# A change to a kernel

A Trainium2 kernel in raw Bass. Each change is traced through the code before it is run; then its result is given, and at the end why.

## The inputs

From the reference program:

~~~python
kernel_name = 'mk_conv_preact_d2_conv_nhwc256_r2_291665'
_drawn_inputs = setup_inputs
def setup_inputs(seed: int=0):
    np.random.seed(seed)
    _w = jnp.asarray
    def _rec_inputs():
        import jax
        import jax.numpy as jnp
        _gk = jax.random.key(seed)
        x = 7.22e-05 + 1 * jax.random.normal(jax.random.fold_in(_gk, 1), (32, 32, 32, 128), jnp.float32)
        return x
    x = _rec_inputs()
    def _L0_conv_setup():
        import jax, jax.numpy as jnp
        import numpy as np
        B, V, H, CIN, S = (32, 32, 32, 128, 128)
        key = jax.random.key(seed)
        k1, k2 = jax.random.split(key)
        x = jax.random.normal(k1, (B, V, H, CIN), dtype=jnp.float32)
        accumulators = jax.random.uniform(k2, (V, H, CIN, S), dtype=jnp.float32, minval=0.1, maxval=1.1)
        return {'x': x, 'accumulators': accumulators}
    _L0_conv_all = _L0_conv_setup()
    _L0_conv_in = {k: v for k, v in _L0_conv_all.items() if k in ('accumulators',)}
    del _L0_conv_all
    def _L1_conv_setup():
        import jax, jax.numpy as jnp
        import numpy as np
        NEG_SLOPE = 0.01
        LN_EPS = 1e-05
        L2_EPS = 1e-12
        key = jax.random.key(seed)
        ks = jax.random.split(key, 8)
        B, T, N, C = (16, 32, 32, 128)
        local_feat = jax.random.normal(ks[0], (B, T, N, C), dtype=jnp.float32)
        global_feat = jax.random.normal(ks[1], (B, C), dtype=jnp.float32)
        pos = jax.random.normal(ks[2], (B, T * N, 3), dtype=jnp.float32)
        adj_w = jax.random.normal(ks[3], (C, C), dtype=jnp.float32) * (1.0 / np.sqrt(C))
        affine_w = jax.random.normal(ks[4], (C, C), dtype=jnp.float32) * np.sqrt(2.0 / C)
        affine_b = jnp.zeros((C,), dtype=jnp.float32)
        ln_g = jnp.ones((C,), dtype=jnp.float32)
        ln_b = jnp.zeros((C,), dtype=jnp.float32)
        return {'local_feat': local_feat, 'global_feat': global_feat, 'pos': pos, 'adj_w': adj_w, 'affine_w': affine_w, 'affine_b': affine_b, 'ln_g': ln_g, 'ln_b': ln_b}
    _L1_conv_all = _L1_conv_setup()
    _L1_conv_in = {k: v for k, v in _L1_conv_all.items() if k in ('global_feat', 'pos', 'adj_w', 'affine_w', 'affine_b', 'ln_g', 'ln_b')}
    del _L1_conv_all
    return {'x': x, 'L0_conv_accumulators': _L0_conv_in['accumulators'], 'L1_conv_global_feat': _L1_conv_in['global_feat'], 'L1_conv_pos': _L1_conv_in['pos'], 'L1_conv_adj_w': _L1_conv_in['adj_w'], 'L1_conv_affine_w': _L1_conv_in['affine_w'], 'L1_conv_affine_b': _L1_conv_in['affine_b'], 'L1_conv_ln_g': _L1_conv_in['ln_g'], 'L1_conv_ln_b': _L1_conv_in['ln_b']}
def setup_inputs(seed=0):
    import zlib
    import numpy as np
    out = dict(_drawn_inputs(seed))
    spreads = {'L1_conv_affine_b': (0.0, 0.1), 'L1_conv_ln_g': (1.0, 0.2), 'L1_conv_ln_b': (0.0, 0.1)}
    factors = {}
    for name, (base, spread) in spreads.items():
        noise = np.random.default_rng([zlib.crc32(name.encode()), seed]).standard_normal(out[name].shape)
        drawn = base * np.exp(spread * noise) if base else spread * noise
        out[name] = jnp.asarray(drawn.astype(out[name].dtype))
    for name, factor in factors.items():
        out[name] = (out[name] * factor).astype(out[name].dtype)
    return out
~~~

## The kernel

This version passes the check below. Parts that the changes do not touch are left out, as marked.

~~~python
from contextlib import ExitStack
import concourse.bass as bass
import numpy as np
from concourse import mybir
F32 = mybir.dt.float32
F32R = mybir.dt.float32r
I32 = mybir.dt.int32
ALU = mybir.AluOpType
ACT = mybir.ActivationFunctionType
AX = mybir.AxisListType
P = 128
B = 32
NPOS = 1024
C = 128
G = 32
GC = C // G
GN_EPS, LN_EPS, NORM_MIN, SLOPE, SHARP = 1e-5, 1e-5, 1e-12, 0.01, 5.0
# ... lines 18 to 29 left out
NS = 12
TT = NPOS // P
HW = NPOS // 2
HT = TT // 2
# ... lines 34 to 39 stand in the diff
def casts_before(g):
    return (g // UN) * len(CAST) + sum(k < g % UN for k in CAST)
def build(nc, x, acc, adj_w, aff_w, aff_b, ln_g, ln_b, out):
    ctx = ExitStack()
    with ctx:
        def sem(name):
            return ctx.enter_context(nc.semaphore(name))
        def sb(name, shape, dt=F32, c=ctx):
            return c.enter_context(nc.sbuf_tensor(name, shape, dt))
        X = sb("X", [P, B, NPOS])
        ident = sb("ident", [P, P])
        Ac = sb("Ac", [P, C])
        b1 = sb("b1", [P, C])
        Bm = sb("Bm", [P, C])
        Dm = sb("Dm", [P, 32])
        ones = sb("ones", [P, 32])
# ... lines 56 to 61 stand in the diff
        l0 = ExitStack()
        Wt = sb("Wt", [P, WS, CP, C], c=l0)
        LL = sb("LL", [P, 2, 2, CJ * C], c=l0)
# ... lines 65 to 72 left out
        squares = sb("squares", [P, C], c=tmp)
# ... lines 74 to 84 left out
        tmp.close()
# ... lines 86 to 103 stand in the diff
        qy = sb("qy", [P, QH], c=l1)
        qa = sb("qa", [P, QH], c=l1)
# ... lines 106 to 111 stand in the diff
        SETUP = PS[:, 7, :]
        SL = [PS[:, i, :] for i in range(RING)]
        OO = [PS[:, i, :] for i in (4, 5)]
        W0, W1 = PS[:, 6, :], PS[:, 7, :]
        params_loaded = sem("params_loaded")
        consts_made = sem("consts_made")
        setup_steps = sem("setup_steps")
# ... lines 119 to 125 left out
        stat_steps = sem("stat_steps")
# ... lines 127 to 130 left out
        logs_ready = sem("logs_ready")
# ... lines 132 to 137 stand in the diff
        n2_clamped = sem("n2_clamped")
# ... lines 139 to 141 left out
        nT_ready = sem("nT_ready")
        nTh_ready = sem("nTh_ready")
        nTl_ready = sem("nTl_ready")
        queries_made = sem("queries_made")
# ... lines 146 to 152 stand in the diff
        weights_ready = sem("weights_ready")
        weights_cast = sem("weights_cast")
# ... lines 155 to 167 stand in the diff
        stored = sem("stored")
        g_pe = sem("g_pe")
        g_act = sem("g_act")
        g_dve = sem("g_dve")
# ... lines 172 to 174 left out
        def half(e):
# ... lines 176 to 181 stand in the diff
        GD_PREP, GA_PREP, GP_PREP = 18, 3, 5
        GD_FIN, GA_FIN, GP_FIN = 9, 2, 2
        GD = GD_PREP + TT * GD_TILE + 2 * GD_FIN
        GA = GA_PREP + TT * GA_TILE + 2 * GA_FIN
# ... lines 186 to 188 left out
        def _(sp):
# ... lines 190 to 197 left out
            for ch in range(NCH):
                if ch >= WS:
# ... lines 200 to 227 stand in the diff
                    sp.wait_ge(g_dve, b * GD + 5)
                    for q in range(Q):
                        sp.dma_start(SQ[:, q * QR:(q + 1) * QR], broadcast(n2y[32 * q:32 * q + 1, :])).then_inc(g_dma, 16)
# ... lines 231 to 247 left out
        def _(pool):
# ... lines 249 to 272 left out
            def difference(c):
                pool.wait_ge(logs_ready, c + 1)
                pool.tensor_tensor(LL[:, c % 2, 0, :], LL[:, c % 2, 0, :], LL[:, c % 2, 1, :], ALU.subtract)\
                    .then_inc(diff_ready, 1)
# ... lines 277 to 311 stand in the diff
                attention()
            with pool.Else():
                pool.wait_ge(stat_steps, 2 * NS)
        @block.scalar
        def _(act):
# ... lines 317 to 324 left out
            def exps(g, images):
                for b in images:
                    act.activation(ET[:, g % 2, b, :], X[:, b, g * GP:(g + 1) * GP], ACT.Exp,
                                   bias=NB[:, b:b + 1], scale=RS[:, b:b + 1]).then_inc(exps_ready, 1)
# ... lines 329 to 338 left out
            for c in range(NCH):
# ... lines 340 to 343 left out
                    exps(g + 1, range(i * per, (i + 1) * per))
# ... lines 345 to 354 stand in the diff
                act.activation(n2a[:, :], n2x[:, :], ACT.Ln).then_inc(n2_roots, 1)
                act.wait_ge(n2_roots, 2 * b + 1)
                if b:
                    act.wait_ge(rn_loaded, 64 * b)
# ... lines 359 to 376 stand in the diff
                sl = SL[g % RING]
                act.wait_ge(logits_ready, g + 1)
                if k not in CAST:
                    if g >= RING:
                        act.wait_ge(attended, g - RING + 1)
                    act.activation(Ph[:, g % RING, :], sl, ACT.Exp, scale=SHARP)
                act.activation(sl, sl, ACT.Exp, scale=SHARP).then_inc(weights_ready, 1)
# ... lines 384 to 440 stand in the diff
                        act.wait_ge(g_pe, p + (at + 1))
                        act.activation(qa[:, :], W1[:, 0:QH], ACT.Ln).then_inc(g_act, 1)
                        act.wait_ge(g_act, a + (GA_PREP + TT * GA_TILE + e * GA_FIN + 1))
                        act.activation(qy[:, :], qa[:, :], ACT.Exp, scale=-0.5).then_inc(g_act, 1)
# ... lines 445 to 451 left out
        def _(dve):
# ... lines 453 to 462 left out
            dve.tensor_copy(Ac[:, :], SETUP[:, 0:C]).then_inc(setup_steps, 1)
            dve.tensor_copy(b1[:, :], SETUP[:, C:2 * C]).then_inc(setup_steps, 1)
# ... lines 465 to 470 stand in the diff
            def piece(turn, m, b):
                w = NPOS // PIECES[turn]
                return dve.bn_stats(st[:, b, m, :], X[:, b, m * w:(m + 1) * w])
# ... lines 474 to 531 left out
                done = piece(1, PIECES[1] - 1, b)
# ... lines 533 to 547 stand in the diff
                                         op1=ALU.mult).then_inc(n2_steps, 1)
# ... lines 549 to 551 left out
                dve.scalar_tensor_tensor(out=n2y[:, :], in0=n2a[:, :], scalar=1.5, in1=n2y[:, :], op0=ALU.add,
                                         op1=ALU.mult).then_inc(n2_steps, 1)
            def queries_lower(b, e):
# ... lines 555 to 568 stand in the diff
                dve.wait_ge(weights_ready, g + 1)
                if g >= RING:
                    dve.wait_ge(attended, g - RING + 1)
# ... lines 572 to 574 left out
                dve.tensor_tensor(Pl[:, r, :], SL[r], Ph[:, r, :].bitcast(F32), ALU.subtract)\
# ... lines 576 to 647 stand in the diff
                    dve.wait_ge(g_act, a + 3)
                    dve.scalar_tensor_tensor(out=n2a[:, :], in0=n2x[:, :], scalar=-0.5, in1=n2y[:, :], op0=ALU.mult,
# ... lines 650 to 652 left out
                    step(4)
# ... lines 654 to 664 stand in the diff
                        dve.tensor_copy(uTh[:, e, :], w).then_inc(g_dve, 1)
                        step(9 + 2 * e)
                        dve.tensor_tensor(uTl[:, e, :], w, uTh[:, e, :].bitcast(F32), ALU.subtract).then_inc(g_dve, 1)
# ... lines 668 to 677 left out
                    for t in range(TT):
                        at, pt = GD_PREP + t * GD_TILE, GP_PREP + t * GP_TILE
                        dve.wait_ge(g_pe, p + (pt + 1))
                        dve.reduce_max(gmx[:, :], PS[:, 0:2, :].rearrange("p a c -> p (a c)"), AX.X).then_inc(g_dve, 1)
# ... lines 682 to 688 stand in the diff
                        if e:
                            dve.wait_ge(g_dma, b * GM + 16 * (2 * Q + 1))
                        dve.tensor_copy(Op[:, :], OO[e]).then_inc(g_dve, 1)
# ... lines 692 to 707 left out
                        dve.scalar_tensor_tensor(out=F[:, :], in0=F[:, :], scalar=SLOPE, in1=F[:, :], op0=ALU.mult,
                                                 op1=ALU.max).then_inc(g_dve, 1)
# ... lines 710 to 720 stand in the diff
                general()
        @block.tensor
        def _(pe):
# ... lines 724 to 758 left out
            def transposes(c):
# ... lines 760 to 763 left out
                for j in range(CJ):
                    last = pe.transpose(TR[u][:, j * C:(j + 1) * C], LL[:, u, 0, j * C:(j + 1) * C], ident[:, :])
# ... lines 766 to 774 left out
            def three(out_, lh, ll, rh, rl, start=True, stop=True):
# ... lines 776 to 789 stand in the diff
                for t in range(HT):
                    last = pe.matmul(w[:, t * C:(t + 1) * C], z[:, (e * HT + t) * C:(e * HT + t + 1) * C], Ac[:, :],
                                     start=True, stop=True)
                return last
# ... lines 794 to 819 stand in the diff
                if m == 0:
                    pe.wait_ge(uTl_ready, 2 * b + e + 1)
# ... lines 822 to 825 left out
                three(SL[g % RING], nTh[:, b % 2, t], nTl[:, b % 2, t], uTh[:, u, :], uTl[:, u, :])\
                    .then_inc(logits_ready, 1)
            def attend(g):
# ... lines 829 to 890 stand in the diff
# ... lines 891 to 894 left out
                        for i in (0, 1):
                            last = three(SL[i], uTh[:, e, n], uTl[:, e, n], nTh[:, 0, half(i)], nTl[:, 0, half(i)])
                        last.then_inc(g_pe, 1)
                        pe.wait_ge(g_act, a + (GA_PREP + t + 1))
                        if t:
# ... lines 900 to 911 stand in the diff
                        last.then_inc(g_pe, 1)
# ... lines 913 to 919 stand in the diff
# ... lines 920 to 945 left out
~~~

## The check

Each version is built for the chip and then run in the instruction-level simulator with its race detector on. The run must end, and the outputs must be finite and agree with the reference within bounds. A version can fail by a data race, a semaphore race, a deadlock, NaN or inf, wrong values, a read of memory that it has not written, or a refusal by the build. The simulator fills memory that was never written with NaN and refuses most reads of bytes that still belong to an earlier tile.

## Change 1, to the kernel above

~~~diff
--- before.py
+++ after.py
@@ -34,6 +34,9 @@
 UN = 2 * TT
 RING = 4
 LAG = 4
+PAIRS = 3
+AWAY = 5
+BACK = 9
 CAST = (3, 7, 11, 14)
 QR = NPOS // Q
 QH = HW // Q
@@ -56,6 +59,7 @@
         Whi = sb("Whi", [P, C], F32R)
         Wlo = sb("Wlo", [P, C], F32R)
         lbc = sb("lbc", [P, 1])
+        lb01 = sb("lb01", [P, 1])
         RS = sb("RS", [P, B])
         NB = sb("NB", [P, B])
         flag = sb("flag", [1, 1], I32)
@@ -86,18 +90,17 @@
         ET = sb("ET", [P, 2, B, GP], c=l0)
         l0.close()
         l1 = ExitStack()
-        ZB = sb("ZB", [P, 2, NPOS], c=l1)
+        ZB = sb("ZB", [P, NPOS], c=l1)
         SQ = sb("SQ", [P, NPOS], c=l1)
         nTh = sb("nTh", [P, 2, NPOS], F32R, l1)
         nTl = sb("nTl", [P, 2, NPOS], F32R, l1)
         uTh = sb("uTh", [P, 3, HW], F32R, l1)
         uTl = sb("uTl", [P, 3, HW], F32R, l1)
-        hh = sb("hh", [P, 3, HT, C], F32R, l1)
-        hl = sb("hl", [P, 3, HT, C], F32R, l1)
+        hh = sb("hh", [P, 4, HT, C], F32R, l1)
+        hl = sb("hl", [P, 4, HT, C], F32R, l1)
         Ph = sb("Ph", [P, RING, HW], F32R, l1)
         Pl = sb("Pl", [P, RING, HW], F32R, l1)
-        Op = sb("Op", [P, HW], c=l1)
-        F = sb("F", [P, HW], c=l1)
+        OpF = sb("OpF", [P, 2, HW], c=l1)
         n2x = sb("n2x", [P, QR], c=l1)
         n2y = sb("n2y", [P, QR], c=l1)
         n2a = sb("n2a", [P, QR], c=l1)
@@ -106,6 +109,13 @@
         gmx = sb("gmx", [P, 1], c=l1)
         gnm = sb("gnm", [P, 1], c=l1)
         l1.close()
+        room = [X[:, B - AWAY + i, :] for i in range(AWAY)]
+        ZT = [ZB[:, :], room[0]]
+        pairs = [OpF[:, :, :]] + [r.rearrange("p (t c) -> p t c", t=2) for r in room[1:PAIRS]]
+        hf = room[3].rearrange("p (e c) -> p e c", e=2)
+        qys = [qy[:, :], room[4][:, 0:QH]]
+        Op, F = OpF[:, 0, :], OpF[:, 1, :]
+        GT = OpF[:, :, :].rearrange("p t c -> p (t c)")
         PS = ctx.enter_context(nc.psum_tensor("PS", [P, 8, 512], F32))
         TR = [PS[:, i, :] for i in (4, 5)]
         MISC = PS[:, 6, :]
@@ -132,6 +142,8 @@
         diff_ready = sem("diff_ready")
         transposed = sem("transposed")
         x_added = sem("x_added")
+        spilled = [sem(f"spilled{i}") for i in range(AWAY)]
+        returned = sem("returned")
         z_ready = sem("z_ready")
         sq_ready = sem("sq_ready")
         n2_made = sem("n2_made")
@@ -146,7 +158,7 @@
         uTh_ready = sem("uTh_ready")
         uTl_ready = sem("uTl_ready")
         values_made = sem("values_made")
-        biased = sem("biased")
+        hf_ready = sem("hf_ready")
         hh_ready = sem("hh_ready")
         hl_ready = sem("hl_ready")
         logits_ready = sem("logits_ready")
@@ -155,13 +167,12 @@
         weights_split = sem("weights_split")
         attended = sem("attended")
         output_taken = sem("output_taken")
-        osq_ready = sem("osq_ready")
         q_made = sem("q_made")
         q_roots = sem("q_roots")
         q_steps = sem("q_steps")
-        rq_loaded = sem("rq_loaded")
+        rq_loaded = [sem(f"rq_loaded{e}") for e in (0, 1)]
+        output_scaled = sem("output_scaled")
         y_made = sem("y_made")
-        y_scaled = sem("y_scaled")
         y_shifted = sem("y_shifted")
         leaky_done = sem("leaky_done")
         residual_added = sem("residual_added")
@@ -176,6 +187,14 @@
             return slice(e * HW, (e + 1) * HW)
         def uslot(b, e):
             return e * (1 + b % 2)
+        def hslot(b, e):
+            return 2 * (b % 2) + e
+        def place(b):
+            return b if b < B - AWAY else b - (B - AWAY)
+        def out_of(n):
+            return pairs[n % PAIRS][:, 0, :]
+        def fac_of(n):
+            return pairs[n % PAIRS][:, 1, :]
         def broadcast(row):
             return row.unsqueeze(1).broadcast_to([1, P, row.shape[-1]])
         GD_TILE, GA_TILE, GP_TILE = 3, 1, 3
@@ -200,28 +219,43 @@
                     sp.wait_ge(products_ready, ch - WS + 1)
                 sp.dma_start(Wt[:, ch % WS, :, :], acc[ch, :, :].rearrange("k (i s) -> k i s", s=C))\
                     .then_inc(weights_loaded[ch % WS], 16)
+            def spill(i):
+                sp.dma_start(out[B - AWAY + i, :, :], room[i]).then_inc(spilled[i], 16)
             def load_rn(b):
                 sp.wait_ge(n2_steps, 3 * (b + 1))
+                if b:
+                    sp.wait_ge(nTl_ready, b)
                 for q in range(Q):
                     sp.dma_start(SQ[:, q * QR:(q + 1) * QR], broadcast(n2y[32 * q:32 * q + 1, :])).then_inc(rn_loaded, 16)
             def load_rq(b, e):
-                sp.wait_ge(q_steps, 3 * (2 * b + e + 1))
+                n = 2 * b + e
+                sp.wait_ge(q_steps, 3 * (n + 1))
                 for q in range(Q):
-                    sp.dma_start(F[:, q * QH:(q + 1) * QH], broadcast(qy[32 * q:32 * q + 1, :])).then_inc(rq_loaded, 16)
+                    sp.dma_start(fac_of(n)[:, q * QH:(q + 1) * QH],
+                                 broadcast(qys[e][32 * q:32 * q + 1, :])).then_inc(rq_loaded[e], 16)
             def store(b, e):
                 sp.wait_ge(residual_added, 2 * b + e + 1)
-                sp.dma_start(out[b, :, half(e)], X[:, b, half(e)]).then_inc(stored, 16)
+                sp.dma_start(out[b, :, half(e)], X[:, place(b), half(e)]).then_inc(stored, 16)
+            def bring_back(i):
+                sp.dma_start(X[:, i, :], out[B - AWAY + i, :, :]).then_inc(returned, 16)
             def attention():
-                for b in range(-2, B + 1):
-                    if b >= 1:
-                        store(b - 1, 0)
+                sp.wait_ge(stat_steps, 2 * NS)
+                for i in range(AWAY):
+                    spill(i)
+                for b in range(-2, B + 2):
+                    if b >= 2:
+                        store(b - 2, 0)
+                        store(b - 2, 1)
+                    if b == BACK:
+                        sp.wait_ge(stored, 16 * 2 * (BACK - 1))
+                        for i in range(AWAY):
+                            sp.wait_ge(spilled[i], 16)
+                            bring_back(i)
+                    if 1 <= b <= B:
+                        load_rq(b - 1, 0)
                         load_rq(b - 1, 1)
                     if b + 2 < B:
                         load_rn(b + 2)
-                    if b >= 1:
-                        store(b - 1, 1)
-                    if 0 <= b < B:
-                        load_rq(b, 0)
                 sp.wait_ge(stored, 16 * 2 * B)
             def general():
                 with sp.Fori(0, B) as b:
@@ -277,35 +311,43 @@
             for c in range(NCH):
                 difference(c)
             def unit_tokens(b):
-                if b:
-                    pool.wait_ge(values_made, 2 * b)
                 pool.wait_ge(z_ready, b + 1)
                 pool.wait_ge(rn_loaded, 64 * (b + 1))
-                pool.tensor_tensor(ZB[:, (b - 1) % 2, :], ZB[:, b % 2, :], SQ[:, :], ALU.mult).then_inc(nT_ready, 1)
+                pool.tensor_tensor(SQ[:, :], ZT[b % 2], SQ[:, :], ALU.mult).then_inc(nT_ready, 1)
             def tokens_lower(b):
                 pool.wait_ge(nTh_ready, b + 1)
-                pool.tensor_tensor(nTl[:, b % 2, :], ZB[:, (b - 1) % 2, :], nTh[:, b % 2, :].bitcast(F32),
+                pool.tensor_tensor(nTl[:, b % 2, :], SQ[:, :], nTh[:, b % 2, :].bitcast(F32),
                                    ALU.subtract).then_inc(nTl_ready, 1)
-            def output_squares(b, e):
-                pool.wait_ge(output_taken, 2 * b + e + 1)
-                if 2 * b + e:
-                    pool.wait_ge(residual_added, 2 * b + e)
-                pool.tensor_tensor(F[:, :], Op[:, :], Op[:, :], ALU.mult).then_inc(osq_ready, 1)
+            def values_lower(b, e):
+                pool.wait_ge(hh_ready, 2 * b + e + 1)
+                s = hslot(b, e)
+                pool.tensor_tensor(hl[:, s, :, :].rearrange("p t c -> p (t c)"), hf[:, e, :],
+                                   hh[:, s, :, :].rearrange("p t c -> p (t c)").bitcast(F32), ALU.subtract)\
+                    .then_inc(hl_ready, 1)
+            def scale_output(b, e):
+                n = 2 * b + e
+                pool.wait_ge(rq_loaded[e], 64 * (b + 1))
+                pool.tensor_tensor(fac_of(n), out_of(n), fac_of(n), ALU.mult).then_inc(output_scaled, 1)
             def add_residual(b, e):
-                pool.wait_ge(leaky_done, 2 * b + e + 1)
-                xv = X[:, b, half(e)]
-                pool.tensor_tensor(xv, xv, F[:, :], ALU.add).then_inc(residual_added, 1)
+                n = 2 * b + e
+                pool.wait_ge(leaky_done, n + 1)
+                xv = X[:, place(b), half(e)]
+                pool.tensor_tensor(xv, xv, out_of(n), ALU.add).then_inc(residual_added, 1)
             def attention():
-                for b in range(-1, B + 1):
+                for b in range(-1, B + 2):
+                    if b >= 2:
+                        add_residual(b - 2, 0)
                     if b + 1 < B:
                         unit_tokens(b + 1)
+                    if b >= 2:
+                        add_residual(b - 2, 1)
+                    if b + 1 < B:
+                        values_lower(b + 1, 0)
                         tokens_lower(b + 1)
-                    if b >= 1:
-                        add_residual(b - 1, 0)
-                        output_squares(b - 1, 1)
-                        add_residual(b - 1, 1)
-                    if 0 <= b < B:
-                        output_squares(b, 0)
+                        values_lower(b + 1, 1)
+                    if 1 <= b <= B:
+                        scale_output(b - 1, 0)
+                        scale_output(b - 1, 1)
             pool.wait_ge(flag_ready, 1)
             bounded = pool.value_load(flag[0:1, 0:1], min_val=0, max_val=1)
             with pool.If(bounded == 1):
@@ -345,10 +387,16 @@
                 logs(c)
             roots(1)
             def token_squares(b):
-                act.wait_ge(stat_steps, 2 * NS)
-                if b:
-                    act.wait_ge(nT_ready, b)
-                act.activation(SQ[:, :], X[:, b, :], ACT.Square, bias=NB[:, b:b + 1], scale=RS[:, b:b + 1])\
+                if b < 2:
+                    act.wait_ge(stat_steps, 2 * NS)
+                    if b:
+                        act.wait_ge(spilled[0], 16)
+                else:
+                    act.wait_ge(nT_ready, b - 1)
+                    act.wait_ge(values_made, 2 * (b - 1))
+                if b == B - AWAY:
+                    act.wait_ge(returned, 16 * AWAY)
+                act.activation(ZT[b % 2], X[:, place(b), :], ACT.Square, bias=NB[:, b:b + 1], scale=RS[:, b:b + 1])\
                     .then_inc(sq_ready, 1)
             def norm_roots(b):
                 act.wait_ge(n2_clamped, b + 1)
@@ -359,18 +407,17 @@
                 act.activation(n2y[:, :], n2a[:, :], ACT.Exp, scale=-0.5).then_inc(n2_roots, 1)
             def tokens_upper(b):
                 act.wait_ge(nT_ready, b + 1)
-                act.activation(nTh[:, b % 2, :], ZB[:, (b - 1) % 2, :], ACT.Copy).then_inc(nTh_ready, 1)
+                act.activation(nTh[:, b % 2, :], SQ[:, :], ACT.Copy).then_inc(nTh_ready, 1)
             def queries_upper(b, e):
-                n = 2 * b + e + 1
-                act.wait_ge(queries_made, n)
+                act.wait_ge(queries_made, 2 * b + e + 1)
                 if b and e == 0:
                     act.wait_ge(logits_ready, UN * (b - 1) + TT)
                 act.activation(uTh[:, uslot(b, e), :], W0, ACT.Copy).then_inc(uTh_ready, 1)
             def values_upper(b, e):
-                act.wait_ge(biased, 2 * b + e + 1)
-                if b and e == 0:
-                    act.wait_ge(attended, UN * (b - 1) + TT + HT)
-                act.activation(hh[:, uslot(b, e), :, :], W0.rearrange("p (t c) -> p t c", c=C), ACT.Copy)\
+                act.wait_ge(hf_ready, 2 * b + e + 1)
+                if b >= 2:
+                    act.wait_ge(attended, UN * (b - 2) + TT + HT * (e + 1))
+                act.activation(hh[:, hslot(b, e), :, :].rearrange("p t c -> p (t c)"), hf[:, e, :], ACT.Copy)\
                     .then_inc(hh_ready, 1)
             def weights(b, k):
                 g = UN * b + k
@@ -384,57 +431,73 @@
             def take_output(b, e):
                 n = 2 * b + e
                 act.wait_ge(attended, UN * b + (e + 1) * TT)
-                if n:
-                    act.wait_ge(y_made, n)
-                act.activation(Op[:, :], OO[e], ACT.Copy).then_inc(output_taken, 1)
+                if n >= PAIRS:
+                    act.wait_ge(residual_added, n - PAIRS + 1)
+                elif n:
+                    act.wait_ge(spilled[n], 16)
+                act.activation(out_of(n), OO[e], ACT.Copy).then_inc(output_taken, 1)
+                act.activation(fac_of(n), OO[e], ACT.Square).then_inc(output_taken, 1)
             def deviation_roots(b, e):
                 n = 2 * b + e
                 act.wait_ge(q_made, n + 1)
-                act.activation(qa[:, :], W1[:, 0:QH], ACT.Ln).then_inc(q_roots, 1)
+                if n:
+                    act.wait_ge(q_steps, 3 * n)
+                act.activation(qa[:, :], (W0, W1)[e][:, 0:QH], ACT.Ln).then_inc(q_roots, 1)
                 act.wait_ge(q_roots, 2 * n + 1)
-                if n:
-                    act.wait_ge(rq_loaded, 64 * n)
-                act.activation(qy[:, :], qa[:, :], ACT.Exp, scale=-0.5).then_inc(q_roots, 1)
+                if b:
+                    act.wait_ge(rq_loaded[e], 64 * b)
+                elif e:
+                    act.wait_ge(spilled[4], 16)
+                act.activation(qys[e], qa[:, :], ACT.Exp, scale=-0.5).then_inc(q_roots, 1)
+            def shift_rows(b, e):
+                n = 2 * b + e
+                act.wait_ge(y_made, n + 1)
+                act.activation(out_of(n), (W1, W0)[e], ACT.Identity, bias=lb01[:, :], scale=SLOPE).then_inc(y_shifted, 1)
             def attention():
-                for b in range(-2, B + 1):
+                for b in range(-2, B + 2):
                     for k in range(UN):
                         if 0 <= b < B:
                             weights(b, k)
-                        if k == 1 and 0 <= b < B:
-                            values_upper(b, 1)
-                        if k == 4 and b >= 1:
-                            take_output(b - 1, 1)
-                        if k == 4 and 0 <= b + 1 < B:
-                            tokens_upper(b + 1)
-                        if k == 5 and b + 2 < B:
-                            token_squares(b + 2)
-                        if k == 7 and b >= 1:
+                        if k == 0 and b >= 2:
+                            shift_rows(b - 2, 1)
+                        if k == 1 and 0 <= b + 1 < B:
+                            values_upper(b + 1, 0)
+                        if k == 3:
+                            if 1 <= b <= B:
+                                take_output(b - 1, 1)
+                                deviation_roots(b - 1, 0)
+                            if 0 <= b + 1 < B:
+                                tokens_upper(b + 1)
+                        if k == 4:
+                            if 0 <= b + 1 < B:
+                                values_upper(b + 1, 1)
+                            if b + 2 < B:
+                                token_squares(b + 2)
+                        if k == 7 and b + 2 < B:
+                            norm_roots(b + 2)
+                        if k == 7 and 1 <= b <= B:
                             deviation_roots(b - 1, 1)
-                        if k == 8 and b + 2 < B:
-                            norm_roots(b + 2)
                         if k == 9 and 0 <= b + 1 < B:
                             queries_upper(b + 1, 0)
-                        if k == 11 and 0 <= b + 1 < B:
+                        if k == 12 and 0 <= b + 1 < B:
                             queries_upper(b + 1, 1)
                         if k == 12 and 0 <= b < B:
                             take_output(b, 0)
-                        if k == 15 and 0 <= b < B:
-                            deviation_roots(b, 0)
-                        if k == 15 and 0 <= b + 1 < B:
-                            values_upper(b + 1, 0)
+                        if k == 13 and 1 <= b <= B:
+                            shift_rows(b - 1, 0)
             def general():
                 act.wait_ge(stat_steps, 2 * NS)
                 with act.Fori(0, B) as b:
                     d, p, a = b * GD, b * GPE, b * GA
                     act.wait_ge(g_dve, d + 1)
-                    act.activation(SQ[:, :], ZB[:, 0, :], ACT.Square).then_inc(g_act, 1)
+                    act.activation(SQ[:, :], ZB[:, :], ACT.Square).then_inc(g_act, 1)
                     act.wait_ge(g_dve, d + 2)
                     act.activation(n2a[:, :], n2x[:, :], ACT.Ln).then_inc(g_act, 1)
                     act.wait_ge(g_act, a + 2)
                     act.activation(n2y[:, :], n2a[:, :], ACT.Exp, scale=-0.5).then_inc(g_act, 1)
                     for t in range(TT):
                         act.wait_ge(g_dve, d + (GD_PREP + t * GD_TILE + 2))
-                        act.activation(ZB[:, 0, :], PS[:, 0:2, :].rearrange("p a c -> p (a c)"), ACT.Exp,
+                        act.activation(ZB[:, :], PS[:, 0:2, :].rearrange("p a c -> p (a c)"), ACT.Exp,
                                        bias=gnm[:, :], scale=SHARP).then_inc(g_act, 1)
                     for e in (0, 1):
                         at = GP_PREP + TT * GP_TILE + e * GP_FIN
@@ -465,6 +528,7 @@
             dve.wait_ge(setup_steps, 8)
             dve.memset(Ac[:, C - 1:C], 0.0).then_inc(setup_steps, 1)
             dve.memset(b1[:, C - 1:C], 1.0).then_inc(setup_steps, 1)
+            dve.tensor_scalar(lb01[:, :], lbc[:, :], SLOPE, None, ALU.mult).then_inc(setup_steps, 1)
             dve.wait_ge(bound_summed, 1)
             dve.tensor_scalar(flag[0:1, 0:1], SETUP[0:1, 3 * C:3 * C + 1], SHARP**4, LIMIT**4, ALU.mult, ALU.is_le)\
                 .then_inc(flag_ready, 1)
@@ -533,15 +597,12 @@
             done.then_inc(stat_pieces, 1)
             statistics(1)
             def tokens(b):
-                if b:
-                    dve.wait_ge(nTl_ready, b)
-                else:
-                    dve.wait_ge(stat_steps, 2 * NS)
-                dve.tensor_scalar(ZB[:, b % 2, :], X[:, b, :], RS[:, b:b + 1], NB[:, b:b + 1], ALU.mult, ALU.add)\
+                dve.wait_ge(n2_made, b + 1)
+                dve.tensor_scalar(ZT[b % 2], X[:, place(b), :], RS[:, b:b + 1], NB[:, b:b + 1], ALU.mult, ALU.add)\
                     .then_inc(z_ready, 1)
             def clamp(b):
                 dve.wait_ge(n2_made, b + 1)
-                dve.tensor_scalar(n2x[:, :], W1[:, 0:QR], NORM_MIN**2, None, ALU.max).then_inc(n2_clamped, 1)
+                dve.tensor_scalar(n2x[:, :], W0[:, 0:QR], NORM_MIN**2, None, ALU.max).then_inc(n2_clamped, 1)
             def inverse_norms(b):
                 dve.wait_ge(n2_roots, 2 * b + 2)
                 dve.scalar_tensor_tensor(out=n2a[:, :], in0=n2x[:, :], scalar=-0.5, in1=n2y[:, :], op0=ALU.mult,
@@ -555,14 +616,14 @@
                 dve.wait_ge(uTh_ready, 2 * b + e + 1)
                 dve.tensor_tensor(uTl[:, uslot(b, e), :], W0, uTh[:, uslot(b, e), :].bitcast(F32), ALU.subtract)\
                     .then_inc(uTl_ready, 1)
-            def values_bias(b, e):
+            def values_full(b, e):
                 dve.wait_ge(values_made, 2 * b + e + 1)
-                v = W0.rearrange("p (t c) -> p t c", c=C)
-                dve.tensor_tensor(v, v, b1[:, :].unsqueeze(1).broadcast_to([P, HT, C]), ALU.add).then_inc(biased, 1)
-            def values_lower(b, e):
-                dve.wait_ge(hh_ready, 2 * b + e + 1)
-                dve.tensor_tensor(hl[:, uslot(b, e), :, :], W0.rearrange("p (t c) -> p t c", c=C),
-                                  hh[:, uslot(b, e), :, :].bitcast(F32), ALU.subtract).then_inc(hl_ready, 1)
+                if b:
+                    dve.wait_ge(hl_ready, 2 * (b - 1) + e + 1)
+                elif e == 0:
+                    dve.wait_ge(spilled[3], 16)
+                dve.tensor_tensor(hf[:, e, :].rearrange("p (t c) -> p t c", c=C), W1.rearrange("p (t c) -> p t c", c=C),
+                                  b1[:, :].unsqueeze(1).broadcast_to([P, HT, C]), ALU.add).then_inc(hf_ready, 1)
             def weights(b, k):
                 g = UN * b + k
                 r = g % RING
@@ -576,72 +637,53 @@
                     .then_inc(weights_split, 1)
             def inverse_deviations(b, e):
                 n = 2 * b + e
+                y = qys[e]
                 dve.wait_ge(q_roots, 2 * n + 2)
-                dve.scalar_tensor_tensor(out=qa[:, :], in0=W1[:, 0:QH], scalar=-0.5, in1=qy[:, :], op0=ALU.mult,
+                dve.scalar_tensor_tensor(out=qa[:, :], in0=(W0, W1)[e][:, 0:QH], scalar=-0.5, in1=y, op0=ALU.mult,
                                          op1=ALU.mult).then_inc(q_steps, 1)
                 dve.wait_ge(q_steps, 3 * n + 1)
-                dve.tensor_tensor(qa[:, :], qa[:, :], qy[:, :], ALU.mult).then_inc(q_steps, 1)
+                dve.tensor_tensor(qa[:, :], qa[:, :], y, ALU.mult).then_inc(q_steps, 1)
                 dve.wait_ge(q_steps, 3 * n + 2)
-                dve.scalar_tensor_tensor(out=qy[:, :], in0=qa[:, :], scalar=1.5, in1=qy[:, :], op0=ALU.add,
+                dve.scalar_tensor_tensor(out=y, in0=qa[:, :], scalar=1.5, in1=y, op0=ALU.add,
                                          op1=ALU.mult).then_inc(q_steps, 1)
-            def scale_rows(b, e):
-                n = 2 * b + e
-                dve.wait_ge(y_made, n + 1)
-                dve.wait_ge(rq_loaded, 64 * (n + 1))
-                dve.tensor_tensor(F[:, :], W1, F[:, :], ALU.mult).then_inc(y_scaled, 1)
-            def shift_rows(b, e):
-                n = 2 * b + e
-                dve.wait_ge(y_scaled, n + 1)
-                dve.tensor_scalar(F[:, :], F[:, :], lbc[:, :], None, ALU.add).then_inc(y_shifted, 1)
             def leaky(b, e):
                 n = 2 * b + e
                 dve.wait_ge(y_shifted, n + 1)
-                dve.scalar_tensor_tensor(out=F[:, :], in0=F[:, :], scalar=SLOPE, in1=F[:, :], op0=ALU.mult,
+                dve.scalar_tensor_tensor(out=out_of(n), in0=(W1, W0)[e], scalar=lbc[:, :], in1=out_of(n), op0=ALU.add,
                                          op1=ALU.max).then_inc(leaky_done, 1)
             def attention():
-                for b in range(-2, B + 1):
+                for b in range(-2, B + 2):
                     for k in range(UN):
                         if 0 <= b < B:
                             weights(b, k)
-                        if k == 0 and 0 <= b < B:
-                            values_lower(b, 0)
-                        if k == 1 and 0 <= b < B:
-                            values_bias(b, 1)
-                        if k == 2 and 0 <= b < B:
-                            values_lower(b, 1)
-                        if k == 3 and b >= 1:
-                            scale_rows(b - 1, 0)
-                            shift_rows(b - 1, 0)
-                        if k == 4 and b >= 1:
-                            leaky(b - 1, 0)
-                        if k == 7 and b >= 1:
+                        if k == 0 and 0 <= b + 1 < B:
+                            values_full(b + 1, 0)
+                        if k == 0 and b >= 2:
+                            leaky(b - 2, 1)
+                        if k == 3 and 0 <= b + 1 < B:
+                            values_full(b + 1, 1)
+                        if k == 4 and 1 <= b <= B:
+                            inverse_deviations(b - 1, 0)
+                        if k == 6 and b + 2 < B:
+                            clamp(b + 2)
+                            tokens(b + 2)
+                        if k == 7 and 1 <= b <= B:
                             inverse_deviations(b - 1, 1)
-                        if k == 7 and b + 2 < B:
-                            if b > -2:
-                                tokens(b + 2)
-                            clamp(b + 2)
                         if k == 8 and b + 2 < B:
                             inverse_norms(b + 2)
                         if k == 9 and 0 <= b + 1 < B:
                             queries_lower(b + 1, 0)
-                        if k == 11 and 0 <= b + 1 < B:
+                        if k == 12 and 0 <= b + 1 < B:
                             queries_lower(b + 1, 1)
-                        if k == 11 and b >= 1:
-                            scale_rows(b - 1, 1)
-                            shift_rows(b - 1, 1)
-                        if k == 12 and b >= 1:
-                            leaky(b - 1, 1)
-                        if k == 14 and 0 <= b + 1 < B:
-                            values_bias(b + 1, 0)
-                        if k == 15 and 0 <= b < B:
-                            inverse_deviations(b, 0)
+                        if k == 13 and 1 <= b <= B:
+                            leaky(b - 1, 0)
             def general():
                 with dve.Fori(0, B) as b:
                     d, p, a = b * GD, b * GPE, b * GA
                     xb = X[:, bass.ds(b, 1), :].rearrange("c o n -> c (o n)")
                     def step(i):
                         dve.wait_ge(g_dve, d + i)
-                    dve.tensor_scalar(ZB[:, 0, :], xb, RS[:, bass.ds(b, 1)], NB[:, bass.ds(b, 1)], ALU.mult, ALU.add)\
+                    dve.tensor_scalar(ZB[:, :], xb, RS[:, bass.ds(b, 1)], NB[:, bass.ds(b, 1)], ALU.mult, ALU.add)\
                         .then_inc(g_dve, 1)
                     dve.wait_ge(g_pe, p + 1)
                     dve.tensor_scalar(n2x[:, :], W1[:, 0:QR], NORM_MIN**2, None, ALU.max).then_inc(g_dve, 1)
@@ -654,11 +696,11 @@
                     dve.scalar_tensor_tensor(out=n2y[:, :], in0=n2a[:, :], scalar=1.5, in1=n2y[:, :], op0=ALU.add,
                                              op1=ALU.mult).then_inc(g_dve, 1)
                     dve.wait_ge(g_dma, b * GM + 16 * Q)
-                    dve.tensor_tensor(ZB[:, 1, :], ZB[:, 0, :], SQ[:, :], ALU.mult).then_inc(g_dve, 1)
+                    dve.tensor_tensor(GT, ZB[:, :], SQ[:, :], ALU.mult).then_inc(g_dve, 1)
                     step(6)
-                    dve.tensor_copy(nTh[:, 0, :], ZB[:, 1, :]).then_inc(g_dve, 1)
+                    dve.tensor_copy(nTh[:, 0, :], GT).then_inc(g_dve, 1)
                     step(7)
-                    dve.tensor_tensor(nTl[:, 0, :], ZB[:, 1, :], nTh[:, 0, :].bitcast(F32), ALU.subtract)\
+                    dve.tensor_tensor(nTl[:, 0, :], GT, nTh[:, 0, :].bitcast(F32), ALU.subtract)\
                         .then_inc(g_dve, 1)
                     dve.wait_ge(g_pe, p + 3)
                     for e, w in ((0, W0), (1, W1)):
@@ -682,7 +724,7 @@
                         step(at + 1)
                         dve.tensor_scalar(gnm[:, :], gmx[:, :], -SHARP, None, ALU.mult).then_inc(g_dve, 1)
                         dve.wait_ge(g_pe, p + (pt + 2))
-                        dve.tensor_copy(ZB[:, 1, :], PS[:, 2:4, :].rearrange("p a c -> p (a c)")).then_inc(g_dve, 1)
+                        dve.tensor_copy(GT, PS[:, 2:4, :].rearrange("p a c -> p (a c)")).then_inc(g_dve, 1)
                     for e in (0, 1):
                         at, pt = GD_PREP + TT * GD_TILE + e * GD_FIN, GP_PREP + TT * GP_TILE + e * GP_FIN
                         dve.wait_ge(g_pe, p + (GP_PREP + TT * GP_TILE + e * GP_FIN))
@@ -710,11 +752,9 @@
                         step(at + 8)
                         xv = X[:, bass.ds(b, 1), half(e)].rearrange("c o n -> c (o n)")
                         dve.tensor_tensor(xv, xv, F[:, :], ALU.add).then_inc(g_dve, 1)
-            tokens_first = 0
             dve.wait_ge(flag_ready, 1)
             bounded = dve.value_load(flag[0:1, 0:1], min_val=0, max_val=1)
             with dve.If(bounded == 1):
-                tokens(tokens_first)
                 attention()
             with dve.Else():
                 dve.wait_ge(stat_steps, 2 * NS)
@@ -776,14 +816,14 @@
                 pe.matmul(out_, lh, rh, start=start, stop=False)
                 pe.matmul(out_, lh, rl, start=False, stop=False)
                 return pe.matmul(out_, ll, rh, start=False, stop=stop)
-            def norms_into(w):
+            def norms_into(w, squares):
                 for q in range(Q):
-                    last = pe.matmul(w[32 * q:32 * q + 32, 0:QR], ones[:, :], SQ[:, q * QR:(q + 1) * QR],
+                    last = pe.matmul(w[32 * q:32 * q + 32, 0:QR], ones[:, :], squares[:, q * QR:(q + 1) * QR],
                                      start=True, stop=True)
                 return last
-            def deviations_into(w):
+            def deviations_into(w, squares):
                 for q in range(Q):
-                    last = pe.matmul(w[32 * q:32 * q + 32, 0:QH], Dm[:, :], F[:, q * QH:(q + 1) * QH],
+                    last = pe.matmul(w[32 * q:32 * q + 32, 0:QH], Dm[:, :], squares[:, q * QH:(q + 1) * QH],
                                      start=True, stop=True)
                 return last
             def values_into(w, z, e):
@@ -794,26 +834,33 @@
             def norms(b):
                 pe.wait_ge(sq_ready, b + 1)
                 if b >= 3:
-                    pe.wait_ge(q_steps, 3 * (2 * (b - 3) + 1) + 1)
-                elif b:
-                    pe.wait_ge(n2_clamped, b)
-                norms_into(W1).then_inc(n2_made, 1)
+                    pe.wait_ge(q_steps, 3 * (2 * (b - 3)) + 1)
+                elif b == 2:
+                    pe.wait_ge(uTl_ready, 2)
+                elif b == 1:
+                    pe.wait_ge(n2_clamped, 1)
+                norms_into(W0, ZT[b % 2]).then_inc(n2_made, 1)
             def queries(b, e):
                 if e:
                     pe.wait_ge(uTl_ready, 2 * b + 1)
                 else:
                     pe.wait_ge(nTl_ready, b + 1)
-                    if b:
-                        pe.wait_ge(hl_ready, 2 * b)
+                    if b + 1 < B:
+                        pe.wait_ge(n2_clamped, b + 2)
+                    else:
+                        pe.wait_ge(q_steps, 3 * (2 * (b - 2)) + 1)
                 h = half(e)
                 three(W0, Whi[:, :], Wlo[:, :], nTh[:, b % 2, h], nTl[:, b % 2, h]).then_inc(queries_made, 1)
             def values(b, e):
                 if e:
-                    pe.wait_ge(hl_ready, 2 * b + 1)
+                    pe.wait_ge(hf_ready, 2 * b + 1)
                 else:
                     pe.wait_ge(z_ready, b + 1)
-                    pe.wait_ge(uTl_ready, 2 * b + 2)
-                values_into(W0, ZB[:, b % 2, :], e).then_inc(values_made, 1)
+                    if b >= 3:
+                        pe.wait_ge(leaky_done, 2 * (b - 3) + 1)
+                    elif b:
+                        pe.wait_ge(hf_ready, 2 * b)
+                values_into(W1, ZT[b % 2], e).then_inc(values_made, 1)
             def logits(b, k):
                 e, m = divmod(k, TT)
                 g = UN * b + k
@@ -829,62 +876,71 @@
                 b, k = divmod(g, UN)
                 e, m = divmod(k, TT)
                 if m == 0 and b:
-                    pe.wait_ge(output_taken, 2 * b + e - 1)
+                    pe.wait_ge(output_taken, 2 * (2 * (b - 1) + e + 1))
                 if k % HT == 0 and k < TT:
                     pe.wait_ge(hl_ready, 2 * b + k // HT + 1)
                 pe.wait_ge(weights_split, g + 1)
-                s, t = uslot(b, m // HT), m % HT
+                s, t = hslot(b, m // HT), m % HT
                 three(OO[e], hh[:, s, t, :], hl[:, s, t, :], Ph[:, g % RING, :], Pl[:, g % RING, :],
                       start=m == 0, stop=m == TT - 1).then_inc(attended, 1)
             def deviations(b, e):
                 n = 2 * b + e
-                pe.wait_ge(osq_ready, n + 1)
-                if n:
-                    pe.wait_ge(y_scaled, n)
-                deviations_into(W1).then_inc(q_made, 1)
+                pe.wait_ge(output_taken, 2 * (n + 1))
+                if e:
+                    if b + 2 < B:
+                        pe.wait_ge(hf_ready, 2 * (b + 2) + 2)
+                    else:
+                        pe.wait_ge(leaky_done, n - 2)
+                elif b:
+                    pe.wait_ge(leaky_done, n)
+                else:
+                    pe.wait_ge(uTl_ready, 2 * (b + 1) + 2)
+                deviations_into((W0, W1)[e], fac_of(n)).then_inc(q_made, 1)
             def rows(b, e):
                 n = 2 * b + e
-                pe.wait_ge(q_steps, 3 * n + 1)
-                if e and b + 3 < B:
-                    pe.wait_ge(n2_clamped, b + 4)
-                pe.matmul(W1, Bm[:, :], Op[:, :], start=True, stop=True).then_inc(y_made, 1)
+                pe.wait_ge(output_scaled, n + 1)
+                if e == 0:
+                    pe.wait_ge(q_steps, 3 * (n + 1) + 1)
+                elif b + 2 < B:
+                    pe.wait_ge(uTl_ready, 2 * (b + 2) + 2)
+                pe.matmul((W1, W0)[e], Bm[:, :], fac_of(n), start=True, stop=True).then_inc(y_made, 1)
             def attention():
-                for b in range(-2, B + 1):
+                for b in range(-2, B + 2):
                     for k in range(UN):
                         g = UN * b + k - LAG
                         if 0 <= g < UN * B:
                             attend(g)
                         if 0 <= b < B:
                             logits(b, k)
-                        if k == 1 and 0 <= b < B:
-                            values(b, 1)
-                        if k == 2 and b >= 1:
+                        if k == 0 and 0 <= b + 1 < B:
+                            values(b + 1, 0)
+                        if k == 0 and b >= 2:
+                            rows(b - 2, 1)
+                        if k == 3 and 0 <= b + 1 < B:
+                            values(b + 1, 1)
+                        if k == 3 and 1 <= b <= B:
+                            deviations(b - 1, 0)
+                        if k == 6 and b + 2 < B:
+                            norms(b + 2)
+                        if k == 7 and 1 <= b <= B:
+                            deviations(b - 1, 1)
+                        if k == 9 and 0 <= b + 1 < B:
+                            queries(b + 1, 0)
+                        if k == 12 and 0 <= b + 1 < B:
+                            queries(b + 1, 1)
+                        if k == 13 and 1 <= b <= B:
                             rows(b - 1, 0)
-                        if k == 6 and b >= 1:
-                            deviations(b - 1, 1)
-                        if k == 7 and b + 2 < B:
-                            norms(b + 2)
-                        if k == 8 and 0 <= b + 1 < B:
-                            queries(b + 1, 0)
-                        if k == 10 and 0 <= b + 1 < B:
-                            queries(b + 1, 1)
-                        if k == 10 and b >= 1:
-                            rows(b - 1, 1)
-                        if k == 13 and 0 <= b + 1 < B:
-                            values(b + 1, 0)
-                        if k == 14 and 0 <= b < B:
-                            deviations(b, 0)
             def general():
                 with pe.Fori(0, B) as b:
                     d, a = b * GD, b * GA
                     pe.wait_ge(g_act, a + 1)
-                    norms_into(W1).then_inc(g_pe, 1)
+                    norms_into(W1, SQ[:, :]).then_inc(g_pe, 1)
                     pe.wait_ge(g_dve, d + 8)
                     for e, w in ((0, W0), (1, W1)):
                         three(w, Whi[:, :], Wlo[:, :], nTh[:, 0, half(e)], nTl[:, 0, half(e)]).then_inc(g_pe, 1)
                     pe.wait_ge(g_dve, d + 12)
                     for e, w in ((0, W0), (1, W1)):
-                        values_into(w, ZB[:, 0, :], e).then_inc(g_pe, 1)
+                        values_into(w, ZB[:, :], e).then_inc(g_pe, 1)
                     pe.wait_ge(g_dve, d + GD_PREP)
                     for t in range(TT):
                         e, q = divmod(t, HT)
@@ -900,12 +956,12 @@
                             pe.wait_ge(g_dve, d + at)
                         for m in range(TT):
                             last = pe.transpose(SL[2 + m // HT][:, m % HT * P:(m % HT + 1) * P],
-                                                ZB[:, 0, m * P:(m + 1) * P], ident[:, :])
+                                                ZB[:, m * P:(m + 1) * P], ident[:, :])
                         last.then_inc(g_pe, 1)
                         pe.wait_ge(g_dve, d + (at + 3))
                         o = OO[e][:, n]
                         for m in range(TT):
-                            pt = ZB[:, 1, m * P:(m + 1) * P]
+                            pt = GT[:, m * P:(m + 1) * P]
                             s, r = divmod(m, HT)
                             pe.matmul(o, hh[:, s, r, :].bitcast(F32), pt, start=m == 0, stop=False)
                             last = pe.matmul(o, hl[:, s, r, :].bitcast(F32), pt, start=False, stop=m == TT - 1)
@@ -913,7 +969,7 @@
                     for e in (0, 1):
                         at = GD_PREP + TT * GD_TILE + e * GD_FIN
                         pe.wait_ge(g_dve, d + (at + 2))
-                        deviations_into(W1).then_inc(g_pe, 1)
+                        deviations_into(W1, F).then_inc(g_pe, 1)
                         pe.wait_ge(g_dve, d + (at + 5))
                         pe.matmul(W0, Bm[:, :], Op[:, :], start=True, stop=True).then_inc(g_pe, 1)
                     pe.wait_ge(g_dve, d + GD)
~~~

### Trace

1. Hunks in order.
- Constants `PAIRS`, `AWAY`, `BACK`.
- `lb01` is added.
- `ZB` is halved, `hh`/`hl` get four slots, and `Op`/`F` become `OpF`.
- `room` views of X images 27..31 serve as `ZT[1]`, two output pairs, `hf` and `qys[1]`.
- Semaphores: `spilled[5]`, `returned`, `hf_ready`, `output_scaled`, and `rq_loaded` split in two. `biased`, `osq_ready` and `y_scaled` go.
- SP: spill, bring back, two stores per trip.
- Pool: `values_lower` and `scale_output` in, squares out.
- ACT: squares into `ZT`, output copy plus square, `shift_rows`.
- DVE: `lb01`, `values_full`, shorter tail.
- General path: `GT`, one-slot `ZB`.
- PE: banks W0 (6) and W1 (7) reassigned, loops run to `B + 2`.

2. Space. Before, l1 held ZB 8 K, SQ 4, nT 16, uT 12, h 12, P 16, Op+F 4 = 72 K. After: 4+4+16+12+16+16+4 = 72 K. Small buffers take 3 K + 1 K either way. Printed persistent bytes: 131072 + 2048 + 256 + 1024 + about 350 = about 134750. With 77824 + 8 or 64 that is about 212640 against about 208 KiB. The growth is `lb01` alone, 4 bytes or one padding unit. It fits on the printed lines; lines 65 to 84 are left out.

3. `lb01`: DVE writes it after `setup_steps` 8, from `lbc`. The load wait for `lbc` is in omitted lines. The extra increment comes eleventh, so an omitted wait for 10 still means the two memsets. ACT reads it after `flag_ready`, `stat_steps` and `y_made`, all behind DVE. The operand is `[P,1]`, legal as a bias.

4. Can anything overwrite images 27..31 before their spill? First writers: `ZT[1]` by `token_squares(1)` waits `spilled[0]`. Pairs 1 and 2 wait `spilled[n]` in `take_output`. `hf` waits `spilled[3]` in `values_full(0,0)`, and e = 1 follows on DVE. `qys[1]` waits `spilled[4]` for b = 0, e = 1. SP starts spilling after `stat_steps >= 2*NS`. Each has its own semaphore, one DMA each, count 16.

5. Bring back. At SP trip 9, stores 0..7 have been issued: 16 DMAs, 256 increments. The wait is 16·2·8 = 256, the whole issued total, so no partial counts can satisfy it. Slots 0..4 are then free, and their readers precede `residual_added`. `token_squares(27)` waits `returned` 80, all five DMAs. Tokens and residual for 27..31 follow through `n2_made` and `leaky_done`. The final store to `out[27]` is behind the read of it by the same chain.

6. ZT. `token_squares(b)` overwrites z of b-2; it waits `nT_ready` b-1 (Pool read done) and `values_made` 2(b-1) (both PE reads done). `tokens(b)` overwrites the squares after `n2_made` b+1, so PE has read them. Nothing else reads that slot.

7. SQ. `load_rn(b)` waits `nTl_ready` b. Before that, `tokens_lower(b-1)` waited on `nTh_ready`, so both the ACT and Pool reads are done. `unit_tokens` in place waits `rn_loaded` 64(b+1), and the four next DMAs are not issued before then.

8. W0 in trip b: rows(b-2,1) k0, deviations(b-1,0) k3, norms(b+2) k6, queries(b+1,·) k9 and k12.
- rows(b-2,1) waits `uTl_ready` 2b+2, the last queries.
- deviations(b-1,0) waits `leaky_done` 2(b-1), that is (b-2,1). For image 0 it waits `uTl_ready` 4, queries(1,1).
- norms(b') waits `q_steps` 6(b'-3)+1, the DVE read of deviations. For 2 it waits `uTl_ready` 2, for 1 `n2_clamped` 1.
- queries(b',0) waits `n2_clamped` b'+2. For 31 it waits `q_steps` 175, the read of deviation n = 58.
- Tail: rows(30,1) in trip 32 has only `output_scaled` 62. That implies `rq_loaded[1]`, hence `q_steps` 186, past the n = 60 read.

9. W1: values(b+1,0) k0, values(b+1,1) k3, deviations(b-1,1) k7, rows(b-1,0) k13. values(3,0) waits `leaky_done` 1, rows(0,0). values(1,0) and (2,0) wait `hf_ready` 2 and 4. deviations(0,1) waits `hf_ready` 6, values(2,1). For image 30 `leaky_done` 59 is n = 58, the last W1 user. rows(b,0) waits `q_steps` 3(n+1)+1, the read of deviation (b,1). Both banks are closed on the last trips too.

10. Output pairs. `take_output(n)` waits `residual_added` n-2, so n-3 is finished with the pair. PE reads the squares; `load_rq` overwrites them after `q_steps` 3(n+1). `scale_output` reads out and fac, and `shift_rows` overwrites out only after `y_made`, behind `output_scaled`. `leaky` waits `y_shifted`. OO reuse: `output_taken` is 2 per output, and the wait 2(2(b-1)+e+1) counts both reads. `qa` is rewritten after `q_steps` 3n, and `qys[e]` after its own `rq_loaded[e]` 64b.

11. hh/hl four slots: `values_upper(b,e)` waits `attended` 16(b-2)+8+4(e+1), the last second-pass read of that half. `hf[e]` is rewritten after `hl_ready` 2(b-1)+e+1, which lies behind the ACT read. `attend` waits `hl_ready` and uses `hslot`.

12. Deadlock, trip b. PE k0 values needs a leaky of trip b-1; DVE k0 fills hf; PE rows, ACT shift and DVE leaky follow. Pool then adds residual (b-2,1). ACT k1 makes hh. ACT k3 needs `attended` 16b, which PE gives at its own k3 (g = 16b-1). deviations(b-1,0) needs the k0 leaky. `tokens_upper` needs `unit_tokens(b+1)`, whose norms SP sent in trip b-1. ACT k4 uses hf from DVE k3; PE k6 norms needs the DVE k4 step. SP loads rq after DVE k4 (e = 0) and k7 (e = 1), Pool scales, PE k13 uses the one of e = 0. No later-trip item is waited for.
First trips: -2 does squares and norms of 0; -1 does values(0) and queries(0). In trip 33 rows(31,1), leaky, both residuals of 31 and both stores run. `stored` ends at 1024.

13. Values. `(y+lb)` against `0.01*y + 0.01*lb` is the leaky maximum. Column scaling before `Bm` commutes with the matmul. DVE takes one PSUM tensor input; Pool touches none. Output counters advance as 2b-3, 2b-2 per trip in PE, ACT and DVE alike.

14. General path: GT overlays Op and F. `Op` is first written after the last tile's PE count, and GT next after `g_dma`, which SP issues beyond `g_dve` +5. Image storage is not spilled there.

15. No fault was found. The riskiest new access is the return of images 27..31 into slots 0..4, closed by `sp.wait_ge(stored, 16 * 2 * (BACK - 1))` and `act.wait_ge(returned, 16 * AWAY)`. The residual doubt is the omitted setup lines and the narrow space margin. The forecast is a pass.

Verdict before the run: it passes the check (chance of passing: 88 in 100).

### Result

The version passed the check. It also gave the right result on a Trainium2 chip.

## Why change 1 passed

A near version failed with a data race:

~~~text
RaceCondition: Single-core race (core 0)
WRITE(qa) without proper synchronization with prior op READ(qa) which is DVE instruction #1417, but this WRITE is only synchronized with DVE instructions through #1413.
Prior Instruction I-8566 : DVE TensorScalarPtr wait:S[q_steps]>=176 out=[dt.float32@qy_set:[[128, 128], [1, 128]]] in=[dt.float32@qa_set:[[128, 128], [1, 128]], 1.5, dt.float32@qy_set:[[128, 128], [1, 128]]] op0=AluOpType.add reverse0=False op1=AluOpType.mult reverse1=False apply_transpose=False is_tensor_scalar_addr=False is_scalar_tensor_tensor=True is_tensor_tensor_scan=False negate_second_output=False  update:S[q_steps]++1
[cut]
~~~

From that version to this one:

~~~diff
--- before.py
+++ after.py
@@ -441,4 +441,6 @@
                 n = 2 * b + e
                 act.wait_ge(q_made, n + 1)
+                if n:
+                    act.wait_ge(q_steps, 3 * n)
                 act.activation(qa[:, :], (W0, W1)[e][:, 0:QH], ACT.Ln).then_inc(q_roots, 1)
                 act.wait_ge(q_roots, 2 * n + 1)
~~~

`qa` has one copy. ACT's Ln for output n writes it, and DVE's last `inverse_deviations` step for n-1 reads it. What keeps this right is `act.wait_ge(q_steps, 3 * n)`, the only wait the near version lacks.

The message's reader waits for 176 = 3·58+2, so it is the third step of n = 58, image 29, e = 0. The printed part of the message, which is cut, names no writer instruction; it is likely the Ln of n = 59 in trip 30.

Without the line, that Ln has `q_made`. This comes from `deviations(29, 1)`, which waits `hf_ready` 64, made by DVE at k = 3. The steps of n = 58 follow at k = 4. In earlier trips ACT's `norm_roots(b + 2)` at k = 7 waits `n2_clamped`, and DVE does `clamp(b + 2)` at k = 6, after those steps. In trip 30, `b + 2 < B` is false and that cover is gone. Even n are covered by `leaky_done`.

The kernel before the change had no such wait either. There PE waited `y_scaled` n before the next deviations, and `scale_rows` came after the steps on DVE. The change removes that wait.

The rule, from code and message: a rewrite by another engine must be ordered after the last reader, here by the third `q_steps` increment.

The trace in hindsight. The forecast was right. Step 10 decides it: it closes `qa` by `q_steps` 3n, the very wait the near version lacks, though in half a sentence and without the last-trip reason. Step 15 ranks the return of the spilled images as riskiest; the near run shows that the `qa` wait was a live one too. Steps 2 and 3 rested partly on left-out lines; the pass settles that the space fits and that the setup runs. The general path of step 14 is not shown by any printed result: not run, as far as is printed.

To carry over. When a change reorders a pipeline and drops a semaphore, check each single-copy scratch buffer for a wait on its last reader. Trace the trips near the end, where guards such as `b + 2 < B` remove waits that covered it by accident.
